# A change to a kernel

A Trainium2 kernel in raw Bass. Each change is traced through the code before it is run; then its result is given, and at the end why.

## The inputs

From the reference program:

~~~python
kernel_name = 'mk_adaln_d1_jaxref_r4_22f9aa'
~~~

The reference program's inputs, by name, type and shape:

~~~text
L0_attn_x: float32 [2, 1024, 512]
L0_attn_Wq: float32 [512, 512]
L0_attn_Wk: float32 [32, 512]
L0_attn_Wv: float32 [32, 512]
L0_attn_Wo: float32 [512, 512]
L0_attn_w_pre: float32 [512]
L0_attn_w_qn: float32 [32]
L0_attn_w_kn: float32 [32]
L0_ffn_router_weight: float32 [64, 512]
L0_ffn_e_bias: float32 [64]
L0_ffn_w_gate: float32 [64, 512, 176]
L0_ffn_w_up: float32 [64, 512, 176]
L0_ffn_w_down: float32 [64, 176, 512]
L0_ffn_sh_gate: float32 [512, 176]
L0_ffn_sh_up: float32 [512, 176]
L0_ffn_sh_down: float32 [176, 512]
L0_c: float32 [2, 512]
L0_wmod: float32 [512, 3072]
~~~

## The kernel

This version passes the check below. Parts that the changes do not touch are left out, as marked.

~~~python
import concourse.bass as bass
from concourse import mybir
from contextlib import ExitStack
B, S, D = 2, 1024, 512
H, HD = 16, 32
P = 128
NTOK = B * S
TPB = S // P
NT = NTOK // P
KC = D // P
GH = 4
NG = H // GH
E, EI, TOPK, GROUPS, TOPG = 64, 176, 8, 8, 4
CAP = 2 * 1024 * TOPK // E
# ... lines 15 to 18 left out
EXTRA = CAP
IA = 112
IB = EI - IA
NSH = NTOK // CAP
FRONT = 6
LAST = FRONT + E
TPF = 2
NF = NT // TPF
# ... lines 27 to 36 left out
RT = 4
LANE = 32
X_LOADS = (0, 2), (2, 4), (4, 8), (8, 12), (12, 16)
ROUTES = ((0, 4), (4, 4), (8, 4), (12, 2), (14, 2))
NR = len(ROUTES)
# ... lines 42 to 45 left out
FIRST, END = -3, (NT + 2) * H + H // 2
# ... lines 47 to 53 left out
def build_program(nc, x, c_t, wmod, wq_t, wkv_t, wo_t, w_pre, w_qn, w_kn, router_t, e_bias,
# ... lines 55 to 59 left out
    h2_dram = nc.dram_tensor("h2_dram", [NTOK + EXTRA, D + E], f32).ap()
    acc_dram = [nc.dram_tensor(f"acc_dram{p}", [NTOK + EXTRA, D], f32).ap() for p in range(2)]
    rows_dram = nc.dram_tensor("rows_dram", [B, 4 * D], f32).ap()
    ctx = ExitStack()
    with ctx:
# ... lines 65 to 68 left out
        xres = sb(ctx, "xres", [P, NT, D])
        con = sb(ctx, "con", [P, NCONST])
        mods = sb(ctx, "mods", [P, 3, B, D])
        mcol = sb(ctx, "mcol", [P, 2, KC, B])
# ... lines 73 to 77 left out
        mhalf = sb(ctx, "mhalf", [P, NT + 1])
        token = sb(ctx, "token", [P, NT])
# ... lines 80 to 83 left out
        mv = sb(ctx, "mv", [P, NT, 2])
        ve = sb(ctx, "ve", [P, NT])
        rstd = sb(ctx, "rstd", [P, NT])
        center = sb(ctx, "center", [P, NT])
# ... lines 88 to 102 left out
        ct_s = sb(pre, "ct_s", [P, KC, B])
# ... lines 104 to 138 left out
        wts = sb(att, "wts", [P, RT, E])
# ... lines 140 to 143 left out
        h2 = sb(att, "h2", [P, 2, D])
        h2T = sb(att, "h2T", [P, KC, P])
        sq = sb(att, "sq", [P, H + 1, HD])
        kT = sb(att, "kT", [P, B, S], f32r)
        v_sb = sb(att, "v_sb", [P, B, TPB, HD])
# ... lines 149 to 172 left out
        gb = sb(moe, "gb", [P, B, D])
# ... lines 174 to 178 left out
        sh_d_hi, sh_d_lo = [None] * B, [None] * B
        sh_d_hi[0] = sb(moe, "sh_d_hi0", [P, 2, D], f32r)
        sh_d_lo[0] = sb(moe, "sh_d_lo0", [IA, D], f32r)
        sh_end = sb(moe, "sh_end", [P, NF // 2 * TPF * D - KC * 2 * EI - 5 * D])
        sh_gu_hi = sb(moe, "sh_gu_hi", [P, KC, 2 * EI], f32r)
        sh_gu_lo = sb(moe, "sh_gu_lo", [P, KC, 2 * EI], f32r)
        sh_d_hi[1] = sb(moe, "sh_d_hi1", [P, 2, D], f32r)
        sh_d_lo[1] = sb(moe, "sh_d_lo1", [IA, D], f32r)
# ... lines 187 to 229 left out
        s_h2_out = [sem(f"s_h2_out{p}") for p in range(2)]
        s_wts, s_wts_out = sem("s_wts"), sem("s_wts_out")
# ... lines 232 to 257 left out
        s_hot_row, s_hot_col, s_hot, s_place, s_found, s_slots = (sem("s_" + n) for n in (
            "hot_row", "hot_col", "hot", "place", "found", "slots"))
        s_T, s_xa, s_xd, s_gu, s_act, s_hidden, s_hh, s_hid, s_dn, s_ya, s_yd = (sem("s_e" + n) for n in (
            "T", "xa", "xd", "gu", "act", "hidden", "hh", "hid", "dn", "ya", "yd"))
        s_guh, s_gul, s_dh, s_dl, s_shh, s_shl, s_shg = (sem("s_" + n) for n in (
            "guh", "gul", "dh", "dl", "shh", "shl", "shg"))
# ... lines 264 to 330 left out
        STATS = ((0, 2), (2, 4), (4, 8), (8, 12), (12, 16))
        STATS_AT = 10, 4 * H + 4, 8 * H + 4
        def route_of(t):
            return next(r for r, (begin, n) in enumerate(ROUTES) if begin <= t < begin + n)
        COUNTED, ROUTED = 23, 33
        def route_at(r, n):
            if r < 2:
                return (RT * r + 8) * H + 6 + n // 2 + (1 if n >= COUNTED else 0)
            begin = (NT, NT + 2)[r - 2] * H + (6, -2)[r - 2]
            return begin + n // 4 if n < COUNTED else begin + 7 + (n - COUNTED) // 4
        COUNT_AT = (NT // 2 + 1) * H + 1, (NT // 2 + 5) * H + 1, route_at(2, 0) + 6, route_at(3, 0) + 6
# ... lines 342 to 372 left out
        def stack_due(m):
            found = []
            for t in range(NT):
# ... lines 376 to 381 left out
        def due(m, part, steps=1):
            found = [(*divmod(m - AT[part] - n, H), n) for n in range(steps)]
            return [(t, n) for t, rest, n in found if rest == 0 and 0 <= t < NT]
# ... lines 385 to 399 left out
        def _(sp):
# ... lines 401 to 419 left out
            sp.dma_start(spare[:, :], slot_init).then_inc(s_spare, 16)
            sp.dma_start(steps[:, :, :], numbers).then_inc(s_steps, 16)
            sp.wait_ge(s_rows, 1)
            for n in range(4):
                sp.dma_start(rows_dram[:, n * D:(n + 1) * D], mod_rows[LANE * n:LANE * n + B, :]).then_inc(s_rows_out, 16)
            sp.wait_ge(s_rows_out, 64)
            for b in range(B):
                sp.dma_start(mods[:, :, b, :], rows_dram[b, 0:3 * D].rearrange("(n d) -> n d", d=D).unsqueeze(0)
                             .to_broadcast([P, 3, D])).then_inc(s_gates, 16)
            sp.wait_ge(s_zero, 1)
            def store_weights(r):
                sp.wait_ge(s_wts, r + 1)
                sp.dma_start(h2_dram[r * RT * P:(r + 1) * RT * P, D:D + E].rearrange("(t p) e -> p t e", p=P),
                             wts[:, :, :]).then_inc(s_wts_out, 16)
            zeros = h2[:, :, :].rearrange("p a n -> p (a n)")
            sp.dma_start(h2_dram[NTOK:NTOK + EXTRA, :].rearrange("(t p) n -> p t n", p=P),
                         zeros[:, 0:D + E].unsqueeze(1).to_broadcast([P, EXTRA // P, D + E])).then_inc(s_init, 16)
            for p in range(2):
                sp.dma_start(acc_dram[p].rearrange("(t p) n -> p t n", p=P),
                             zeros[:, 0:D].unsqueeze(1).to_broadcast([P, (NTOK + EXTRA) // P, D])).then_inc(s_init, 16)
            def load_shared(n, at):
                for p in range(2):
                    sp.wait_ge(s_h2_out[p], 16 * (n + 1))
                for h in range(HALVES):
                    sp.dma_start(xg[at % RING][:, h, 0:D], h2_dram[n * CAP + h * P:n * CAP + (h + 1) * P, 0:D])\
                      .then_inc(s_xg[at % RING], 16)
            for t in range(CT * CLOSE):
                if t == CT * (CLOSE - 1):
                    sp.wait_ge(s_mm, pieces_before(NT))
                    sp.wait_ge(s_sc, 2 * steps_before(CLOSE))
                    for b in range(B):
                        sp.dma_start(gb[:, b, :], rows_dram[b, 3 * D:4 * D].unsqueeze(0).to_broadcast([P, D])).then_inc(s_gb, 16)
                    sp.dma_start(sh_gu[:, :, :], sh_gate_up).then_inc(s_sh_w, 16)
                    sp.dma_start(sh_d[:, 0, :], sh_down[0:IA, :]).then_inc(s_sh_w, 16)
                    sp.dma_start(sh_d[0:IB, 1, :], sh_down[IA:EI, :]).then_inc(s_sh_w, 16)
                    for n in range(RING):
                        load_shared(n, n)
                sp.wait_ge(s_h2, t + 1)
                sp.dma_start(h2_dram[t * P:(t + 1) * P, 0:D], h2[:, t % 2, :]).then_inc(s_h2_out[t % 2], 16)
                if t % RT == 0 and t:
                    store_weights(t // RT - 1)
            def load_up(e, p):
                sp.dma_start(e_gu[p][:, :, :], gate_up[ds(e, 1), :, :, :].rearrange("a p c n -> p (a c) n"))\
                  .then_inc(s_wu[p], 16)
            def load_down(e, p):
                sp.dma_start(e_d[p][:, 0, :], w_down[ds(e, 1), 0:IA, :].rearrange("a i n -> (a i) n"))\
                  .then_inc(s_wd[p], 16)
                sp.dma_start(e_d[p][0:IB, 1, :], w_down[ds(e, 1), IA:EI, :].rearrange("a i n -> (a i) n"))\
                  .then_inc(s_wd[p], 16)
            sp.wait_ge(s_sc, 2 * steps_before(NCHUNK))
            sp.wait_ge(s_T, RING)
            load_shared(RING, RING)
            sp.wait_ge(s_pv, steps_before(NCHUNK) // 2)
            sp.wait_ge(s_at, NT)
            for p in range(2):
                load_up(p, p)
                load_down(p, p)
# ... lines 477 to 482 stand in the diff
                    sp.wait_ge(s_gul, e + 1)
                    load_up(e + 2, p)
                    sp.wait_ge(s_dl, e + 1)
                    load_down(e + 2, p)
            av = [acc_dram[p][0:NTOK, :].rearrange("(t p) n -> p t n", p=P) for p in range(2)]
            for n in range(FRONT, NSH):
                sp.wait_ge(s_T, n + E)
                load_shared(n, n + E)
            sp.wait_ge(s_added[0], 16 * HALVES * adds_before(E, 0))
            for c in range(NF):
                if c == NF // 2:
                    sp.wait_ge(s_gul, E)
                    sp.wait_ge(s_dl, E)
                sp.dma_start(first_part(c), av[0][:, TPF * c:TPF * c + TPF, :]).then_inc(s_acc_a[c], 16)
            sp.wait_ge(s_added[1], 16 * HALVES * adds_before(E, 1))
            for c in range(NF):
                sp.dma_start(acc_b[:, c, :, :], av[1][:, TPF * c:TPF * c + TPF, :]).then_inc(s_acc_b[c], 16)
            sp.wait_ge(s_out, 16 * NF)
        @block.gpsimd
        def _(pool):
            def inv_sqrt(dst, src, n):
                return pool.tensor_tensor(dst, src, mhalf[:, 0:n], ALU.pow)
            pool.memset(h2[:, :, :], 0.0).then_inc(s_zero, 1)
            def tiles_rstd(k):
                tiles = slice(*STATS[k])
                pool.wait_ge(s_var, k + 1)
                inv_sqrt(rstd[:, tiles], ve[:, tiles], STATS[k][1] - STATS[k][0])
                pool.drain()
                pool.tensor_tensor(center[:, tiles], center[:, tiles], rstd[:, tiles], ALU.mult).then_inc(s_rstd, 1)
            tiles_rstd(0)
            tiles_rstd(1)
            def head_rms(t):
                pool.wait_ge(s_ms, t + 1)
                inv_sqrt(rr[:, :], ms[:, :], H + 1).then_inc(s_rr, 1)
            def tile_rstd(t):
                slot = t % 2
                pool.wait_ge(s_var2, t + 1)
                inv_sqrt(rstd2[:, slot:slot + 1], ve2[:, slot:slot + 1], 1).then_inc(s_rstd2, 1)
            def causal(q, g, kt):
                n = step_of(q, g, kt)
                pool.wait_ge(s_exp, 2 * n + 2)
                at = first_query(q, kt)
                tile = probs[:, n % PROBS, :, at:at + P]
                pool.affine_select(out=tile, in_=tile, compare_op=ALU.is_ge, fill=0.0, base=0,
                                   pattern=[[0, GH], [1, P]], channel_multiplier=-1).then_inc(s_mask, 1)
            def row_rms(q):
                pool.wait_ge(s_oms, q + 1)
                inv_sqrt(orstd[:, q % 2, :], oms[:, :], CT).then_inc(s_orstd, 1)
            for m in range(FIRST * H, END):
                for q, g, kt in steps_at(m):
                    if kt >= keys(q) - CT:
                        causal(q, g, kt)
                for q in chunk_due(m, "row_rms"):
                    row_rms(q)
                for tile, _ in tile_due(m, "rstd"):
                    tile_rstd(tile)
# ... lines 539 to 546 left out
            for p in range(2):
                pool.wait_ge(s_h2_out[p], 16 * (NT // 2))
            pool.wait_ge(s_slots, 1)
            pool.wait_ge(s_wts_out, 16 * NR)
            pool.wait_ge(s_init, 48)
            def gather(e):
                r = (e + FRONT) % RING
                pool.wait_ge(s_xd, e + FRONT - RING + 1)
                for h in range(HALVES):
                    at = e * HALVES + h
                    pool.indirect_dma_start(
                        out=xg[r][:, h, :], out_offset=None, in_=h2_dram,
                        in_offset=bass.IndirectOffsetOnAxis(ap=slots[:, at:at + 1], axis=0)).then_inc(s_eg[r], 16)
            def add_rows(e):
# ... lines 561 to 566 left out
                pool.wait_ge(s_ya, e + FRONT + 1)
                pool.wait_ge(s_yd, e + FRONT + 1)
# ... lines 569 to 580 left out
        def _(act):
# ... lines 582 to 588 left out
            act.activation(silu_c[:, :, 0:B], ct_s[:, :, :], ACT.Silu).then_inc(s_silu, 1)
# ... lines 590 to 614 left out
            def normalise(t):
                for k, (begin, _) in enumerate(STATS):
                    if t == begin:
# ... lines 618 to 684 left out
            def logits_out(t):
# ... lines 686 to 689 left out
                act.activation(ex[:, t - ROUTES[r][0], :], ps[:, tile_bank(t), 0:E], ACT.Exp, scale=-1.0).then_inc(s_ex, 1)
            def store_rows(t):
                act.wait_ge(s_h2, t + 1)
                act.dma_start(h2_dram[t * P:(t + 1) * P, 0:D], h2[:, t % 2, :]).then_inc(s_h2_out[t % 2], 16)
            def store_weights(r):
                begin, n = ROUTES[r]
                act.wait_ge(s_wts, r + 1)
                act.dma_start(h2_dram[begin * P:(begin + n) * P, D:D + E].rearrange("(t p) e -> p t e", p=P),
                              wts[:, 0:n, :]).then_inc(s_wts_out, 16)
            def weigh(t, half):
                act.wait_ge(s_hot_row, 2 * t + half + 1)
                part = hot_row[:, half, :, :]
                act.activation(part, part, ACT.Copy, scale=token[:, t:t + 1]).then_inc(s_hot, 1)
            flat = "p a n -> p (a n)"
            def shared_up_hi():
                act.wait_ge(s_sh_w, 48)
                act.activation(sh_gu_hi[:, :, :].rearrange(flat), sh_gu[:, :, :].rearrange(flat), ACT.Copy).then_inc(s_shh, 1)
            def shared_down_hi(b):
                act.wait_ge(s_shg, b + 1)
                act.activation(sh_d_hi[b][0:IA, 0, :], sh_gated[0:IA, 0, :], ACT.Copy)
                act.activation(sh_d_hi[b][0:IB, 1, :], sh_gated[0:IB, 1, :], ACT.Copy).then_inc(s_shh, 1)
            act.add_instruction(mybir.InstLoadActFuncSet(name=nc.get_next_instruction_name(), act_func_set_id=LN_EXP_SET))
            for m in range(FIRST * H, END):
# ... lines 713 to 737 left out
                for t, _ in tile_due(m, "out"):
                    logits_out(t)
                for t in range(3 * RT):
                    for half in range(2):
                        if m == hot_at(t) + half:
                            weigh(t, half)
                if m == (NT + 1) * H:
                    shared_up_hi()
                for b in range(B):
                    if m == (NT + 1) * H + 3 + 3 * b:
                        shared_down_hi(b)
                if m == route_at(3, ROUTED - 1):
                    store_weights(3)
            def rows_hi(n, p):
                hold(act, s_gu, n + 1)
                act.wait_ge(s_T, n + 3)
                act.activation(x_hi[p][:, :, :].rearrange(flat), pair(0).rearrange(flat), ACT.Copy).then_inc(s_xa, 1)
            def gates(n, p):
                hold(act, s_hidden, n + 1)
                act.wait_ge(s_gu, n + 3)
                act.activation(gact_a[p][:, :], ps[0:IA, 2 + gate_bank(n, p), 0:CAP], ACT.Silu)
                act.activation(gact_b[p][:, :], ps[0:IB, 4 + gate_bank(n, p), 0:CAP], ACT.Silu).then_inc(s_act, 1)
            def hidden_hi(n, p):
                hold(act, s_dn, n + 1)
                act.wait_ge(s_hidden, n + 3)
                act.activation(hid_hi[p][0:IA, 0, :], hid[:, 0, :], ACT.Copy)
                for r in range(2):
                    last = act.activation(hid_hi[p][r * IB:(r + 1) * IB, 1, :], hid[0:IB, 1, :], ACT.Copy)
                last.then_inc(s_hh, 1)
            def split_down(hi, whole):
                act.activation(hi[0:IA, 0, :], whole[:, 0, :], ACT.Copy)
                return act.activation(hi[0:IB, 1, :], whole[0:IB, 1, :], ACT.Copy)
            def up_hi(e, p, loads):
                hold(act, s_gu, e + (FRONT + 1))
                hold(act, s_wu[p], loads * 16)
                act.activation(e_gu_hi[p][:, :, :].rearrange(flat), e_gu[p][:, :, :].rearrange(flat), ACT.Copy)\
                   .then_inc(s_guh, 1)
            def down_hi(e, p, loads):
                hold(act, s_dn, e + (FRONT + 1))
                hold(act, s_wd[p], loads * 32)
                split_down(e_d_hi[p], e_d[p]).then_inc(s_dh, 1)
            def step(n, p):
                gates(n + 1, 1 - p)
                rows_hi(n + 2, p)
                hidden_hi(n + 1, 1 - p)
            a, b = CT * CLOSE, CT * CLOSE + 1
            rows_hi(0, 0)
            for t in (12, 13):
                for half in range(2):
                    weigh(t, half)
            store_rows(a)
            rows_T(a)
            logits_out(a)
            gates(0, 0)
            rows_hi(1, 1)
            store_rows(b)
            rows_T(b)
# ... lines 795 to 806 stand in the diff
            down_hi(0, 0, 1)
            step(FRONT - 1, 1)
            def weighted(e, p):
                hold(act, s_yfree, e + 1)
                hold(act, s_dn, e + FRONT + 3)
                act.activation(y[p][:, 0, :], ps[:, 6, :], ACT.Copy,
                               scale=weight[:, ds(e * HALVES, 1)]).then_inc(s_ya, 1)
            with act.Fori(0, E // 2 - 1) as i:
                for p in range(2):
                    e = i * 2 + p
                    up_hi(e + 2, p, i + 2)
                    down_hi(e + 1, 1 - p, i + (1 + p))
                    step(e + FRONT, p)
                    weighted(e, p)
            down_hi(E - 1, 1, E // 2)
            for p in range(2):
                step(E - 2 + p + FRONT, p)
                weighted(E - 2 + p, p)
            gates(LAST + 1, 1)
            hidden_hi(LAST + 1, 1)
            ov = out.rearrange("(t p) n -> p t n", p=P)
            for c in range(NF):
                act.wait_ge(s_fin, c + 1)
                act.dma_start(ov[:, TPF * c:TPF * c + TPF, :], xres[:, TPF * c:TPF * c + TPF, :]).then_inc(s_out, 16)
        @block.tensor
        def _(pe):
            def keep_warm(place):
                for _ in range(WARM.get(place, 0)):
                    pe.matmul(ps[:, PV_BANK, :].rearrange("p (a k) -> p a k", k=P), ones_b[:, :], ones_b[:, :].unsqueeze(1).to_broadcast([P, 4, P]), start=True, stop=True)
            def turn_x(t):
                keep_warm(("turn_x", t))
                pe.wait_ge(s_xn, t + 1)
                if t:
                    pe.wait_ge(s_qk, t)
                for cc in range(KC):
                    last = pe.transpose(ps[:, T_BANK, cc * P:(cc + 1) * P], xn[:, cc * P:(cc + 1) * P], ident)
                last.then_inc(s_xT, 1)
            def project_kv(t, cc):
                if cc == 0:
                    keep_warm(("key_value", t))
                    pe.wait_ge(s_hT, t + 1)
                    if 2 <= t < STACK_IN_Z + 3:
                        pe.wait_ge(s_packT, t - 1)
                    if t >= STACK_IN_Z + 3:
                        pe.wait_ge(s_qT, (t - 2) * NG)
                last = pe.matmul(ps[:, T_BANK, 0:2 * HD], hT[:, cc, :], wkv[:, cc, :], start=(cc == 0),
                                 stop=(cc == KC - 1))
                if cc == KC - 1:
                    last.then_inc(s_kv, 1)
            def project_q(t, cc):
                if cc == 0:
                    keep_warm(("query", t))
                    pe.wait_ge(s_kve, t + 1)
                last = pe.matmul(ps[:, T_BANK, :], hT[:, cc, :], wq[:, cc, :], start=(cc == 0), stop=(cc == KC - 1))
                if cc == KC - 1:
                    last.then_inc(s_q, 1)
            def pack(t):
                keep_warm(("pack", t))
                pe.wait_ge(s_parts, t + 1)
                pe.wait_ge(s_hT, min(t + 3, NT))
                pe.wait_ge(s_qk, min(t + 2, NT))
# ... lines 868 to 895 left out
            def stack(t, q4):
                keep_warm(("stack", t))
                if q4 == 0:
# ... lines 899 to 902 left out
                    if t >= STACK_IN_Z:
                        pe.wait_ge(s_packT, min(t + 2, NT))
# ... lines 905 to 909 left out
            def scores(q, g, kt):
# ... lines 911 to 913 left out
                for pr in range(2):
                    if wide_units(2 * n + pr) >= 4:
                        pe.wait_ge(s_exp, 2 * n + pr - 3)
                    elif wide_units(2 * n + pr) >= 2:
                        pe.wait_ge(s_max, pieces_before(NT))
# ... lines 919 to 954 left out
            def out_project(t, half):
                q, j = divmod(t, CT)
                if half == 0 and j == 0:
                    pe.wait_ge(s_oms, q + 1)
                if half == 0 and t == CT * CLOSE - 1:
                    pe.wait_ge(s_qT, NT * NG)
                elif half == 0 and j and q < CLOSE:
                    pe.wait_ge(s_ex, t)
                for g in (2 * half, 2 * half + 1):
                    last = pe.matmul(ps[:, tile_bank(t), :], oT[:, q % 2, g, j * P:(j + 1) * P], wo[:, g, :], start=(g == 0),
                                     stop=(g == NG - 1))
                if half:
# ... lines 967 to 981 left out
            def count(r):
# ... lines 983 to 985 left out
                elif r == 2:
                    pe.wait_ge(s_qT, NT * NG)
# ... lines 988 to 990 left out
                else:
                    pe.wait_ge(s_ex, NT)
                for i in range(ROUTES[r][1]):
# ... lines 994 to 999 left out
            def place(t):
                pe.wait_ge(s_hot, 2 * t + 2)
                pe.wait_ge(s_hot_col, 2 * t + 2)
                pe.wait_ge(s_found, t)
                if t < 2 * RT:
                    pe.wait_ge((s_atd, s_ex, s_atd, s_atd)[t % RT], RT * (t // RT) + (6, 6, 7, 8)[t % RT])
                elif t == 2 * RT:
                    pe.wait_ge(s_posr, 3)
                elif t == CT * CLOSE - 2:
                    pe.wait_ge(s_posr, 4)
                for j in range(TOPK):
                    last = pe.matmul(place_bank(t), hot_row[:, j // 4, :, j % 4], hot_col[:, j // 4, :, j % 4], start=(j == 0), stop=(j == TOPK - 1))
                last.then_inc(s_place, 1)
            def modulation_rows(k):
                if k == 0:
                    for half in range(2):
                        pe.wait_ge(s_rows_in[half], 16)
# ... lines 1017 to 1042 left out
            for m in range(FIRST * H, END):
# ... lines 1044 to 1046 left out
                if 0 <= t < NT:
# ... lines 1048 to 1071 left out
                for tile in range(3 * RT):
                    if m == place_at(tile):
                        place(tile)
                for q in chunk_due(m, "gram"):
                    gram(q)
                for tile, half in tile_due(m, "project", 2):
                    out_project(tile, half)
# ... lines 1079 to 1107 left out
            def up_first(n, p, w_hi, w_lo):
                both, gate, upper = up_parts(n, p)
                pe.wait_ge(s_hidden, n + 2 if isinstance(n, int) and n < EARLY else n + 1)
                pe.wait_ge(s_xa, n + 1)
                for to in (both, gate):
                    for k in range(2):
                        products(to, k, p, w_hi, w_lo)
            def up_second(n, p, w_hi, w_lo):
                both, gate, upper = up_parts(n, p)
                pe.wait_ge(s_xd, n + 1)
                for to in (both, gate):
                    products(to, 2, p, w_hi, w_lo)
            def up_third(n, p, w_hi, w_lo):
                both, gate, upper = up_parts(n, p)
                for k in range(3):
                    last = products(upper, k, p, w_hi, w_lo)
                last.then_inc(s_gu, 1)
            def up(n, p, w_hi, w_lo):
                up_first(n, p, w_hi, w_lo)
                up_second(n, p, w_hi, w_lo)
                up_third(n, p, w_hi, w_lo)
            def down(n, p, w_hi, w_lo):
                pe.wait_ge(s_hid, n + 1)
                pe.wait_ge(s_ya, n)
                pe.wait_ge(s_yd, n)
                products = ((hid_hi[p][0:IA, 0, :], w_hi[0:IA, 0, :]), (hid_hi[p][:, 1, :], w_hi[:, 1, :]),
                            (hid_hi[p][0:IA, 0, :], w_lo[:, :]), (hid_lo[p][0:IA, 0, :], w_hi[0:IA, 0, :]),
                            (hid_lo[p][:, 1, :], w_hi[:, 1, :]))
                for h in range(HALVES):
                    for k, (left, w) in enumerate(products):
                        last = pe.matmul(ps[:, 6 + h, :], left[:, h * P:(h + 1) * P], w, start=(k == 0),
                                         stop=(k == len(products) - 1))
                last.then_inc(s_dn, 1)
            def turn_shared(n):
                turn_rows(n, n % RING, s_xg, n // RING + 1)
            a, b = CT * CLOSE, CT * CLOSE + 1
            turn_shared(0)
            pe.wait_ge(s_ex, a)
            gram(CLOSE)
            place(12)
            for t in (a, b):
                for half in range(2):
                    out_project(t, half)
            place(13)
            pe.wait_ge(s_shl, B)
            up_first(0, 0, sh_gu_hi, sh_gu_lo)
            turn(a)
            up_second(0, 0, sh_gu_hi, sh_gu_lo)
            logits(a)
            up_third(0, 0, sh_gu_hi, sh_gu_lo)
            turn_shared(1)
            turn(b)
            up_first(1, 1, sh_gu_hi, sh_gu_lo)
            logits(b)
            up_second(1, 1, sh_gu_hi, sh_gu_lo)
            up_third(1, 1, sh_gu_hi, sh_gu_lo)
            turn_shared(2)
            pe.wait_ge(s_found, 14)
            down(0, 0, sh_d_hi[0], sh_d_lo[0])
            up(2, 0, sh_gu_hi, sh_gu_lo)
# ... lines 1168 to 1179 stand in the diff
            def expert_down(e, p):
                pe.wait_ge(s_dl, e + 1)
                down(e + FRONT, p, e_d_hi[p], e_d_lo[p])
            def expert_step(e, k, loads):
                expert_up(e + 1, 1 - k % 2)
                turn_rows(e + (FRONT + 2), (k + FRONT + 2) % RING, s_eg, loads)
                expert_down(e, k % 2)
            pe.wait_ge(s_found, NT)
            up(FRONT - 1, 1, sh_gu_hi, sh_gu_lo)
            turn_rows(FRONT, FRONT % RING, s_eg, 1)
            down(FRONT - 2, 0, sh_d_hi[B - 1], sh_d_lo[B - 1])
            expert_up(0, 0)
            turn_rows(FRONT + 1, (FRONT + 1) % RING, s_eg, 1)
            down(FRONT - 1, 1, sh_d_hi[B - 1], sh_d_lo[B - 1])
            with pe.Fori(0, ROUNDS) as i:
                for k in range(ROUND):
                    expert_step(i * ROUND + k, k, i * (ROUND // RING) + ((k + 2) // RING + 1))
            for e in range(ROUNDS * ROUND, E - 2):
                expert_step(e, e % ROUND, (e + 2) // RING + 1)
            expert_up(E - 1, 1)
            turn_rows(LAST, LAST % RING, s_xg, FRONT // RING + 1)
            expert_down(E - 2, 0)
            up(LAST, 0, sh_gu_hi, sh_gu_lo)
            turn_rows(LAST + 1, (LAST + 1) % RING, s_xg, FRONT // RING + 1)
            expert_down(E - 1, 1)
            up(LAST + 1, 1, sh_gu_hi, sh_gu_lo)
            for p in range(2):
                down(LAST + p, p, sh_d_hi[B - 1], sh_d_lo[B - 1])
        @block.vector
        def _(dve):
            dve.memset(ones_b[:, :], 1.0).then_inc(s_blank, 1)
            dve.memset(silu_c[:, :, :], 0.0).then_inc(s_blank, 1)
            dve.memset(kpad[:, :, :].bitcast(f32), 0.0)
            dve.memset(ones[:, :], 1.0)
            dve.memset(mhalf[:, :], -0.5)
            dve.memset(seen[:, :], 0.0)
            dve.memset(seen_b[:, :], 0.0)
            def tile_statistics(t):
                for c, (begin, _) in enumerate(X_LOADS):
                    if t == begin:
                        dve.wait_ge(s_x[c], 16)
                dve.bn_stats(st[:, t % 4, :], xres[:, t, :])
            def end_statistics(k):
                begin, end = STATS[k]
                dve.drain()
                for t in range(begin, end):
                    dve.bn_aggr(mv[:, t, :], st[:, t % 4, :])
                dve.drain()
                dve.tensor_scalar(center[:, begin:end], mv[:, begin:end, 0], -1.0, None, ALU.mult)
                dve.tensor_scalar(ve[:, begin:end], mv[:, begin:end, 1], LN_EPS, None, ALU.add).then_inc(s_var, 1)
            def statistics(k):
                for t in range(*STATS[k]):
                    tile_statistics(t)
                end_statistics(k)
            statistics(0)
            dve.wait_ge(s_con, 16)
            dve.wait_ge(s_small, 48)
# ... lines 1237 to 1248 left out
            dve.tensor_copy(mcol[:, :, :, :], ps[:, 0, 0:2 * P].rearrange("p (m c z) -> p m c z", m=2, c=KC)[:, :, :, 0:B])\
               .then_inc(s_modv, 1)
            statistics(1)
            def modulation_rows(n):
# ... lines 1253 to 1263 left out
                else:
                    dve.drain()
                    shift, scale = slice(LANE, LANE + B), slice(2 * LANE, 2 * LANE + B)
# ... lines 1267 to 1270 left out
            half = HD // 2
            def rotate(t, n):
                i = t % TPB
                shape = [P, H + 1, half]
# ... lines 1275 to 1280 left out
                elif n == 1:
# ... lines 1282 to 1284 left out
                    dve.tensor_tensor(t2[:, :, 0:half], qk[:, :, half:HD],
                                      sin[:, i, 0:half].unsqueeze(1).to_broadcast(shape), ALU.mult)
                    dve.tensor_tensor(t2[:, :, half:HD], qk[:, :, 0:half],
                                      sin[:, i, half:HD].unsqueeze(1).to_broadcast(shape), ALU.mult)
# ... lines 1289 to 1366 left out
            def shift(t):
# ... lines 1368 to 1372 left out
                if t >= 2:
                    dve.wait_ge(s_h2_out[slot], 16 * (t // 2))
# ... lines 1375 to 1381 left out
            def route(r, n):
                begin, size = ROUTES[r]
# ... lines 1384 to 1391 left out
                if n == 0:
                    dve.wait_ge(s_ex, begin + size)
# ... lines 1394 to 1440 left out
                elif n == 18:
                    if r:
                        dve.wait_ge(s_wts_out, 16 * r)
                    dve.tensor_tensor(wts[:, u, :], score[:, u, :], sel[:, u, :], ALU.mult)
                    dve.reduce_sum(selsum[:, :], sel[:, u, :].rearrange("p t e -> p e t"), AX.X)
                elif n == 19:
                    dve.reduce_sum(wsum[:, u], wts[:, u, :], AX.X)
# ... lines 1448 to 1452 left out
                elif n == 22:
                    dve.scalar_tensor_tensor(wts[:, u, :], wts[:, u, :], ROUTED_SCALE,
                                             wrec[:, u].unsqueeze(2).to_broadcast(all_e), ALU.mult, ALU.mult).then_inc(s_wts, 1)
# ... lines 1456 to 1479 left out
            def hot(t, half):
                begin = ROUTES[route_of(t)][0]
                js = slice(4 * half, 4 * half + 4)
                if half == 0:
# ... lines 1484 to 1488 left out
                for dst, src, done in ((hot_row, row16, s_hot_row), (hot_col, col16, s_hot_col)):
                    dve.tensor_tensor(dst[:, half, :, :], steps[:, :, :], src[:, t - begin, js].unsqueeze(1).to_broadcast([P, P, 4]),
# ... lines 1491 to 1513 left out
            def shared_up_lo():
                dve.wait_ge(s_shh, 1)
                lo_part(sh_gu_lo, sh_gu, sh_gu_hi)
            def shared_gated(b):
                if b == 0:
                    dve.wait_ge(s_gb, 16 * B)
# ... lines 1520 to 1522 left out
            def shared_down_lo(b):
                dve.wait_ge(s_shh, b + 2)
                dve.tensor_tensor(sh_d_lo[b][:, :], sh_gated[0:IA, 0, :], sh_d_hi[b][0:IA, 0, :].bitcast(f32), ALU.subtract)
                dve.tensor_tensor(sh_d_hi[b][IB:2 * IB, 1, :], sh_gated[0:IB, 1, :], sh_d_hi[b][0:IB, 1, :].bitcast(f32),
                                  ALU.subtract).then_inc(s_shl, 1)
            for m in range(FIRST * H, END):
# ... lines 1529 to 1531 left out
                if 0 <= t < NT:
# ... lines 1533 to 1539 left out
                for k, at in enumerate(STATS_AT, 2):
                    begin, end = STATS[k]
                    if at <= m < at + end - begin:
                        tile_statistics(begin + m - at)
                    if m == at + end - begin:
# ... lines 1545 to 1563 left out
                if m == (NT + 1) * H + 1:
                    shared_up_lo()
                for b in range(B):
                    if m == (NT + 1) * H + 2 + 3 * b:
                        shared_gated(b)
                    if m == (NT + 1) * H + 4 + 3 * b:
                        shared_down_lo(b)
                for r in range(NR - 1):
                    for n in range(ROUTED):
                        if m == route_at(r, n):
                            route(r, n)
            def rows_lo(n, p):
                dve.wait_ge(s_xa, n + 1)
                lo_part(x_lo[p], pair(0), x_hi[p]).then_inc(s_xd, 1)
            def hidden(n, p):
                dve.wait_ge(s_hh, n)
                dve.wait_ge(s_act, n + 1)
                bank = gate_bank(n, p)
                dve.tensor_tensor(hid[:, 0, :], gact_a[p][:, :], ps[0:IA, 2 + bank, CAP:2 * CAP], ALU.mult)
                dve.tensor_tensor(hid[0:IB, 1, :], gact_b[p][:, :], ps[IB:2 * IB, 4 + bank, 0:CAP], ALU.mult)\
                   .then_inc(s_hidden, 1)
            def hidden_lo(n, p):
                dve.wait_ge(s_hh, n + 1)
                dve.tensor_tensor(hid_lo[p][0:IA, 0, :], hid[:, 0, :], hid_hi[p][0:IA, 0, :].bitcast(f32), ALU.subtract)
                dve.tensor_tensor(hid_lo[p][0:IB, 1, :], hid[0:IB, 1, :], hid_hi[p][0:IB, 1, :].bitcast(f32), ALU.subtract)\
                   .then_inc(s_hid, 1)
                dve.drain()
            def up_lo(e, p):
                dve.wait_ge(s_guh, e + 1)
                lo_part(e_gu_lo[p], e_gu[p], e_gu_hi[p]).then_inc(s_gul, 1)
            def down_lo(e, p):
                dve.wait_ge(s_dh, e + 1)
                dve.tensor_tensor(e_d_lo[p][:, :], e_d[p][:, 0, :], e_d_hi[p][0:IA, 0, :].bitcast(f32), ALU.subtract)
                dve.tensor_tensor(e_d_hi[p][IB:2 * IB, 1, :], e_d[p][0:IB, 1, :], e_d_hi[p][0:IB, 1, :].bitcast(f32),
                                  ALU.subtract)\
                   .then_inc(s_dl, 1)
            def take_weights(e, r):
                dve.wait_ge(s_xa, e + (FRONT + 1))
                dve.tensor_copy(weight[:, ds(e * HALVES, HALVES)], xg[r][:, :, ds(e + D, 1)].rearrange("p h a -> p (h a)"))
            def step(n, p, expert=None, r=None):
                hidden(n + 1, 1 - p)
                if expert is not None:
                    take_weights(expert, r)
                rows_lo(n + 2, p)
                hidden_lo(n + 1, 1 - p)
            def shared_out(n, at):
                dve.wait_ge(s_dn, at + 3)
                for h, done in enumerate((s_ya, s_yd)):
                    xt = xtile(n * HALVES + h)
                    dve.tensor_tensor(xt, xt, ps[:, 6 + h, :], ALU.add).then_inc(done, 1)
                dve.drain()
            a, b = CT * CLOSE, CT * CLOSE + 1
            divide(CLOSE, NG - 1)
            rows_lo(0, 0)
            hot(12, 0)
            hot(12, 1)
            mean_square(CLOSE)
            dve.drain()
            for p in range(2):
                dve.memset(hid_lo[p][IB:2 * IB, 1, :].bitcast(f32), 0.0)
            dve.drain()
            dve.sem_inc(s_hidden, 2)
            collect(12)
            hot(13, 0)
            hot(13, 1)
            residual(a, 0)
            residual(a, 1)
            residual(b, 0)
            shift(a)
            residual(b, 1)
            shift(b)
            collect(13)
            hidden(0, 0)
            rows_lo(1, 1)
            hidden_lo(0, 0)
            for n in range(10):
                route(4, n)
            step(0, 0)
# ... lines 1642 to 1664 stand in the diff
            rows_lo(5, 1)
            hidden_lo(4, 0)
            shared_out(3, 3)
            dve.wait_ge(s_wts_out, 16 * NR)
            up_lo(0, 0)
            step(FRONT - 2, 0, 0, FRONT % RING)
            shared_out(FRONT - 2, FRONT - 2)
            up_lo(1, 1)
            down_lo(0, 0)
            step(FRONT - 1, 1, 1, (FRONT + 1) % RING)
            shared_out(FRONT - 1, FRONT - 1)
            def weighted(e, p):
                dve.wait_ge(s_yfree, e + 1)
                dve.wait_ge(s_dn, e + FRONT + 3)
                dve.tensor_scalar(y[p][:, 1, :], ps[:, 7, :], weight[:, ds(e * HALVES + 1, 1)], None,
                                  ALU.mult).then_inc(s_yd, 1)
            def expert_step(e, k):
                p = k % 2
                up_lo(e + 2, p)
                down_lo(e + 1, 1 - p)
                step(e + FRONT, p, e + 2, (k + FRONT + 2) % RING)
                weighted(e, p)
            def add_gated(c, arrived, part):
                dve.wait_ge(arrived[c], 16)
                dve.tensor_tensor(part, part, gb[:, c // (NF // B), :].unsqueeze(1).to_broadcast([P, TPF, D]), ALU.mult)
                dve.drain()
                xc = xres[:, TPF * c:TPF * c + TPF, :]
                return dve.tensor_tensor(xc, xc, part, ALU.add)
            with dve.Fori(0, ROUNDS) as i:
                for k in range(ROUND):
                    expert_step(i * ROUND + k, k)
            for e in range(ROUNDS * ROUND, E - 2):
                expert_step(e, e % ROUND)
            down_lo(E - 1, 1)
            step(LAST - 2, 0)
            weighted(E - 2, 0)
            add_gated(0, s_acc_a, first_part(0))
            step(LAST - 1, 1)
            weighted(E - 1, 1)
            add_gated(1, s_acc_a, first_part(1))
            add_gated(2, s_acc_a, first_part(2))
            hidden(LAST + 1, 1)
            hidden_lo(LAST + 1, 1)
            shared_out(FRONT, LAST)
            add_gated(3, s_acc_a, first_part(3))
            add_gated(4, s_acc_a, first_part(4))
            shared_out(FRONT + 1, LAST + 1)
            for c in range(5, NF):
                add_gated(c, s_acc_a, first_part(c))
            dve.drain()
            for c in range(NF):
                add_gated(c, s_acc_b, second_part(c)).then_inc(s_fin, 1)
def shape_constants(np):
    p = np.arange(P)
    con = np.zeros((P, NCONST), np.float32)
    con[:, C_ID:C_ID + P] = np.eye(P)
    masks = np.zeros((P, 2 * P), np.float32)
    masks[:, 0:P] = np.where(p[None, :] <= p[:, None], 0.0, -1e30)
    masks[:, P:2 * P] = p[:, None] < p[None, :]
    inv = np.float32(1.0) / np.float32(10000.0) ** (np.arange(0, HD, 2, dtype=np.float32) / np.float32(HD))
    ang = np.arange(S, dtype=np.float32)[:, None] * inv[None, :]
    c, s = np.cos(ang), np.sin(ang)
    tile = lambda a: a.reshape(TPB, P, HD).transpose(1, 0, 2).reshape(P, TPB * HD)
# ... lines 1728 to 1732 left out
    token = (np.arange(NT)[None, :] * P + p[:, None] + 1).astype(np.float32)
# ... lines 1734 to 1736 left out
def kernel(**inputs):
# ... lines 1738 to 1773 left out
    return r.results[0]["out"].reshape(B, S, D)
~~~

## The check

Each version is built for the chip and then run in the instruction-level simulator with its race detector on. The run must end, and the outputs must be finite and agree with the reference within bounds. A version can fail by a data race, a semaphore race, a deadlock, NaN or inf, wrong values, a read of memory that it has not written, or a refusal by the build. The simulator fills memory that was never written with NaN and refuses most reads of bytes that still belong to an earlier tile. The race detector takes semaphore waits and drains, with what follows from them, as order. Queue order serves between TensorE's matmuls and transposes, except in the row-tile case below; on another engine it does not order a compute instruction's write after an earlier compute instruction's read, whatever the distance. It also counts as data races, when nothing orders them, two engines on one PSUM bank and 32-partition quadrant, reads included; two matmuls from different row tiles of one tiling mode into one bank and quadrant; and two Pool instructions in which different Q7 cores both read or both write the same 16 partitions, the cores being counted from each operand's start partition. A wait on an engine's compute instruction covers its earlier compute instructions. Most reads of SBUF or PSUM bytes last written under another tensor's name are refused, padding included.

## Change 1, to the kernel above

~~~diff
--- before.py
+++ after.py
@@ -477,6 +477,10 @@
             for n in range(RING + 1, FRONT):
                 sp.wait_ge(s_T, n)
                 load_shared(n, n)
+            begin, n = ROUTES[NR - 1]
+            sp.wait_ge(s_wts, NR)
+            sp.dma_start(h2_dram[begin * P:(begin + n) * P, D:D + E].rearrange("(t p) e -> p t e", p=P),
+                         wts[:, 0:n, :]).then_inc(s_wts_out, 16)
             with sp.Fori(0, E // 2 - 1) as i:
                 for p in range(2):
                     e = i * 2 + p
@@ -795,12 +799,15 @@
             hidden_hi(0, 0)
             logits_out(b)
             step(0, 0)
-            store_weights(4)
-            for n in range(1, FRONT - 2):
-                step(n, n % 2)
-                if n <= 2:
-                    for half in range(2):
-                        weigh(13 + n, half)
+            step(1, 1)
+            gates(3, 1)
+            rows_hi(4, 0)
+            for half in range(2):
+                weigh(14, half)
+            hidden_hi(3, 1)
+            for half in range(2):
+                weigh(15, half)
+            step(3, 1)
             up_hi(0, 0, 1)
             step(FRONT - 2, 0)
             up_hi(1, 1, 1)
@@ -1168,12 +1175,17 @@
             count(4)
             turn_shared(3)
             down(1, 1, sh_d_hi[0], sh_d_lo[0])
+            up(3, 1, sh_gu_hi, sh_gu_lo)
+            turn_shared(4)
+            down(2, 0, sh_d_hi[0], sh_d_lo[0])
+            up_first(4, 0, sh_gu_hi, sh_gu_lo)
             pe.wait_ge(s_posr, 5)
-            for n in range(2, FRONT - 2):
-                up(n + 1, 1 - n % 2, sh_gu_hi, sh_gu_lo)
-                place(12 + n)
-                turn_shared(n + 2)
-                down(n, n % 2, sh_d_hi[n // (NSH // B)], sh_d_lo[n // (NSH // B)])
+            place(14)
+            up_second(4, 0, sh_gu_hi, sh_gu_lo)
+            up_third(4, 0, sh_gu_hi, sh_gu_lo)
+            turn_shared(5)
+            place(15)
+            down(3, 1, sh_d_hi[0], sh_d_lo[0])
             def expert_up(e, p):
                 pe.wait_ge(s_gul, e + 1)
                 up(e + FRONT, p, e_gu_hi[p], e_gu_lo[p])
@@ -1642,23 +1654,25 @@
             for n in range(10, 18):
                 route(4, n)
             shared_out(0, 0)
+            hidden(2, 0)
             for n in range(18, COUNTED):
                 route(4, n)
-            hidden(2, 0)
-            for n in range(COUNTED, ROUTED):
+            rows_lo(3, 1)
+            for n in range(COUNTED, 28):
                 route(4, n)
+            hidden_lo(2, 0)
+            shared_out(1, 1)
+            for n in range(28, ROUTED):
+                route(4, n)
+            hidden(3, 1)
             hot(14, 0)
             hot(14, 1)
-            rows_lo(3, 1)
-            hidden_lo(2, 0)
-            shared_out(1, 1)
-            hidden(3, 1)
+            rows_lo(4, 0)
+            shared_out(2, 2)
             collect(14)
             hot(15, 0)
             hot(15, 1)
-            rows_lo(4, 0)
             hidden_lo(3, 1)
-            shared_out(2, 2)
             hidden(4, 0)
             collect(15)
             finish_slots()
~~~

### Trace

1. Hunks in order.
- SP: after the `load_shared` loop it waits `s_wts` >= NR (5), then stores `wts` for ROUTES[4] = (14, 2) into `h2_dram` columns D:D+E, adding 16 to `s_wts_out`.
- ACT: `store_weights(4)` goes. The steps are spelled out: step(1,1), gates(3,1), rows_hi(4,0), weigh 14, hidden_hi(3,1), weigh 15, step(3,1).
- PE: up(3), turn 4, down(2) and up_first(4) now precede the `s_posr` 5 wait and place(14). Then come the rest of up(4), turn 5, place(15), down(3).
- DVE: hidden, rows_lo, hidden_lo and shared_out are spread among route(4, 10..32), hot and collect for tiles 14 and 15.

2. Constants. a = CT*CLOSE = 14. CAP = 256, NSH = 8, NSH//B = 4, so tiles 2 and 3 used `sh_d_hi[0]` before; the literal index is the same. `rows_hi(n)` waits `s_T` n+3, and tile 0 is the first turn, so `s_T` carries an offset of 2. `s_gu` and `s_dn` show the same offset, and `s_hidden` gets it from `dve.sem_inc(s_hidden, 2)`. The late wait `s_T` >= n+E before loading slot n+E needs tile n+E-RING turned, which fits RING = 3 exactly. The SP loop is then n = 4, 5.

3. SP placement. Can the new wait starve a load? Loads 3, 4 and 5 need `s_T` 3, 4, 5, so tile 2 turned at most, and all are issued before the new wait. `s_wts` 5 comes from route(4,22), which follows the DVE wait `s_wts_out` 16*4, fed by earlier stores. The SP Fori follows, waiting `s_gul`; up_lo(0,0) itself waits `s_wts_out` 80, so nothing earlier depends on SP's loop. No cycle.

4. SP store data. `begin` = 14, n = 2, giving rows 1792:2048 and `wts[:, 0:2, :]`, as before. Could two stores meet one wait on `s_wts_out`? DVE saw 64 before raising `s_wts` to 5, so the fifth is ordered after the first four landed. Pool waits 80 before gathering. `store_rows` and `load_shared` touch columns 0:D only, disjoint from D:D+E.

5. Removed ACT wait. Did `act.wait_ge(s_wts, 5)` guard anything else? step(1,1) can now overlap route 18..22. It writes gact[0], x_hi[1] and hid_hi[0], all already written by gates(0,0), rows_hi(1,1) and hidden_hi(0,0) before that wait, so there is no first use of aliased space. up_hi(0,0,1) still follows weigh(15), which needs `s_hot_row` 32, after all of route 4. The ordering that mattered survives.

6. PE and PSUM. up(3,1) used to follow `s_posr` 5, and now DVE may still be reading count(4)'s bank. Is that bank one that up(3) writes? `gate_bank` and `place_bank` are left out, but printed orders constrain them. count(4) came straight after up(2,0), its branch printed as waiting only `s_ex` NT, while ACT may be reading up(2)'s banks; so count's bank is outside those. Turn 3 and down(1) also preceded the posr wait, so it is outside 0, 1, 6, 7 too.

7. Does up(3,1) use the same pair as up(2,0)? In the old order place(14) followed up(3) while gates(3) came after weigh 14 on ACT, so nothing ordered place(14) against the gates read; its bank is outside up(3)'s pair. up(4) likewise did not wait for collect(14), so place(14) is outside up(4)'s pair, and by turn 4 and down(2) outside 0, 1, 6, 7. Banks 2..5 remain, in pairs {2,4} and {3,5}. Were up(3) and up(4) in different pairs, no bank would be left. So they share a pair, and `n < EARLY` with `s_hidden` n+2 matches single buffering. The wait `s_found` NT before up(5,1) fits place living in the other pair. Thus up(3), and up_first(4) too, miss the count and place banks.

8. Interleaving place(14) inside up(4)'s open groups: `first_mm` clears bits over its own bank and quadrants only, per the Trainium skill's PSUM page. Different banks, so up(4)'s partial sums stay. Turn 5 before place(15) touches pair(0), already excluded.

9. Deadlock walk, PE side.
- up(3) needs `s_hidden` 5, so hidden(2), now ahead of route 18, and `s_xa` 4, `s_xd` 4 from tile 3.
- rows_lo(3) waits rows_hi(3), whose turn 3 precedes down(1).
- down(1) needs `s_ya` 1: shared_out(0) comes after route 17 and needs only down(0).
- down(2) needs `s_hid` 3 and `s_ya`, `s_yd` 2: hidden_lo(2) and shared_out(1), the latter waiting `s_dn` 4 from down(1). All earlier.

10. Middle. up_first(4) needs `s_hidden` 6: hidden(3) follows route 32 and waits `s_act` 4 from gates(3), fed by up(3). It needs `s_xa` 5 from rows_hi(4), which ACT issues before weigh 14. place(14) needs `s_hot` 30: hot(14), then weigh. up_second(4) needs `s_xd` 5: rows_lo(4) directly after hot(14). shared_out(2) waits `s_dn` 5, down(2), already passed. collect(14) then has place(14).

11. End. hot(15) follows collect(14). ACT's hidden_hi(3) needs `s_hidden` 6 and `s_dn` 4; weigh 15 follows. place(15) needs `s_found` 15 and `s_hot` 32, both reachable. down(3) needs `s_hid` 4, hidden_lo(3) after hot(15), and `s_ya` 3 from shared_out(2). hidden(4) needs gates(4), after weigh 15, with `s_gu` 7 from up_third(4). collect(15) then releases `s_found` NT. No loop forms.

12. Single `hid` buffer. hidden(2) follows hidden_lo(1), hidden(3) follows hidden_lo(2), hidden(4) follows hidden_lo(3); each hidden_lo ends in `dve.drain()`, and `s_hh` n covers ACT's read. x_lo[1] in rows_lo(3) is safe: rows_hi(3) held `s_gu` 4, up(1) done. gates(3) writes gact[1] after `s_hidden` 4, hidden(1) done.

13. DVE neighbours. hot(14) to collect(14) still has shared_out's drain between; hot(15) to collect(15) has hidden_lo's. Route's internal drains are partly left out; between 22 and 23 hidden(2), which had no drain, is replaced by rows_lo(3), so no drain is lost.

14. Forecast: no operand, space or value change appears. The riskiest access is up(3,1) ahead of `s_posr` 5 while DVE reads count(4)'s bank; the old count(4) directly after up(2,0), its branch printed as waiting only `s_ex` NT, puts that bank outside the pair. Unprinted bank maps leave some doubt, but a pass is expected.

Verdict before the run: it passes the check (chance of passing: 83 in 100).

### Result

The version failed with a data race.

~~~text
RaceCondition: Single-core race (core 0)
WRITE(e_gu_lo0) without proper synchronization with prior op READ(h2) that updates s_h2_out0 to 128, but this WRITE only waited on s_h2_out0 >= 112. The prior op is SDMA packets on HWDGE queue of Activation (qActDynamicHW) engines 0,1,2,3,4,5,6,7,8,9,10,11,12,13,14,15 (#9 on engine 0).
Prior Instruction I-3344 : ACT DMACopy wait:S[s_h2]>=15 out=[dt.float32@h2_dram_set+1032192:[[576, 128], [1, 512]]] in=[dt.float32@h2_set:[[1024, 128], [1, 512]]] queue=qActDynamicHW mode=Copy oob_is_err=True cce_op=AluOpType.bypass single_packet=False ant_dge_precooked=True  update:S[s_h2_out0]+=16
Current Instruction I-11644 : DVE TensorTensor wait:S[s_guh]>=1 out=[dt.float32r@e_gu_lo0_set:[[1408, 128], [1, 1408]]] in=[dt.float32@e_gu0_set:[[1408, 128], [1, 1408]], dt.float32@e_gu_hi0_set:[[1408, 128], [1, 1408]]] op=AluOpType.subtract  update:S[s_gul]++1
~~~

## Trying a fix

The read of `h2` is `store_rows(a)`, tile 14: `I-3344` waits `s_h2` >= 15 and brings `s_h2_out0` to 16 * 8 = 128. The later write is `up_lo(0, 0)`, whose `e_gu_lo0` reuses bytes of `h2`. DVE's last wait on that semaphore is in `shift(a)`, 16 * (14 // 2) = 112, which covers tiles up to 12. The old `store_weights(4)` followed both `store_rows` on Activation's queue, so in each ring its completion also implied that their reads were done, and DVE's `s_wts_out` 80 ordered `up_lo`. The change's SP `dma_start` of `wts` moves that completion to other rings. A repair has to supply both row stores' completion, slot 1 included, before `up_lo(0, 0)`. There it also orders what follows `s_gul`, and the store stays on SP.

~~~diff
--- before.py
+++ after.py
@@ -1681,4 +1681,6 @@
             shared_out(3, 3)
             dve.wait_ge(s_wts_out, 16 * NR)
+            for p in range(2):
+                dve.wait_ge(s_h2_out[p], 16 * (NT // 2))
             up_lo(0, 0)
             step(FRONT - 2, 0, 0, FRONT % RING)
~~~

Each `s_h2_out[p]` receives eight stores of 16, so 128 is its final value and Pool already waits for it; no increment is left uncounted. Both row stores are issued long before ACT needs `s_gul`, so no cycle forms. `s_wts_out` 80 still covers the SP read of `wts`. The remaining risk is a second race hidden by this one, from the reordered PSUM work or from left-out aliases that leaned on ACT's old `s_wts` wait. Chance of passing: 86 in 100.

The patched version passed the check.

The run confirms that waiting for the final 128 on both `s_h2_out` semaphores clears the message with the `wts` store still on SP; the patched version was not run on a chip. These are real completion waits, so the fault is cured and no part of the change is given up. The message names only `s_h2_out0`, and the placement of `e_gu_lo0` is left out, so the run does not show that a repair "has to" include slot 1; neither wait was tested alone. The forecast's "before ACT needs `s_gul`" is false: in the printed lines SP and PE wait on `s_gul`, ACT does not.

## Why change 1 failed

The rule that decides the case is on the Trainium skill's DMA page: within one queue of an SDMA engine, a completed later descriptor implies that earlier reads are finished. It promises no such order between the ACT and SP queues. Before the change, `store_weights(4)` stood behind both `store_rows` calls on ACT's queue, so `dve.wait_ge(s_wts_out, 16 * NR)` protected the first `up_lo`. The missing order is real on a chip too, but much work separates the store from `up_lo(0, 0)`, so harm there is unclear.

The trace in hindsight. Step 5 went wrong. It asked whether removing `store_weights(4)` took away a guard, looked only at `act.wait_ge(s_wts, r + 1)`, and closed with "The ordering that mattered survives". Step 4 checked the new store's source, destination and count, but never which earlier transfers its completion had vouched for.

The printed code offered the clue. `dve.wait_ge(s_wts_out, 16 * NR)` stands directly before the first `up_lo`, which reads neither `wts` nor `h2_dram`, so the wait points to a reuse of bytes. `h2` is an `att` buffer whose last two DMA reads come from `store_rows` on ACT. In the printed lines, DVE's waits on `s_h2_out` are only `16 * (t // 2)`, at most 112 against a final 128. The exact placement of `e_gu_lo` is not printed, but the lost order was visible as an open risk.

The bank argument of steps 6 and 7 is indirect; the patched version keeps that order and passed.

To carry over. When a DMA moves to another issuing queue, list the earlier DMAs on the old queue whose reads its completion semaphore covered. Then check that each later write into their source bytes is still ordered after those reads, for example by a wait on their own semaphore for a count that includes them.
